# First hand-synchronised version of the pairwise-interaction kernel: row loading, TensorE transposes and Gram products, block-transposed packing, and row stores across five engine programs

A Trainium2 kernel in raw Bass, reviewed for correctness before it was run.

## The reference

~~~python
import numpy as np
import jax
import jax.numpy as jnp
def _softmax(x, axis=-1):
    return jax.nn.softmax(x, axis=axis)
def _gelu(x):
    return jax.nn.gelu(x, approximate=True)
def _silu(x):
    return jax.nn.silu(x)
def _sigmoid(x):
    return jax.nn.sigmoid(x)
def _layernorm(x, axis=-1, eps=1e-5):
    m = jnp.mean(x, axis=axis, keepdims=True)
    v = jnp.var(x, axis=axis, keepdims=True)
    return (x - m) / jnp.sqrt(v + eps)
def _scatter_add(tgt, idx, src, axis=0):
    return tgt.at[idx].add(src)
def _segment_sum(src, seg, n):
    return jax.ops.segment_sum(src, seg, n)
kernel_name = 'mk_rec_standalone_d1_rec_a5d531'
def setup_inputs(seed: int = 0):
    np.random.seed(seed)
    _w = jnp.asarray
    def _rec_inputs():
        import jax
        import jax.numpy as jnp
        _rk = jax.random.key(seed)
        r_sparse_features = -7.97023e-05 + 0.9999 * jax.random.normal(jax.random.fold_in(_rk, 1), (16384, 3328), jnp.float32)
        r_dense_features = -0.000514642 + 1.00011 * jax.random.normal(jax.random.fold_in(_rk, 2), (16384, 128), jnp.float32)
        return r_sparse_features, r_dense_features
    r_sparse_features, r_dense_features = _rec_inputs()
    def _L0_rec_setup():
        import jax, jax.numpy as jnp
        import numpy as np
        NUM_FEATURES = 26
        EMB_DIM = 128
        BATCH = 16384
        DENSE_DIM = 128
        _IU, _JU = np.triu_indices(NUM_FEATURES, k=1)
        key = jax.random.key(seed)
        k1, k2 = jax.random.split(key)
        sparse_features = jax.random.normal(k1, (BATCH, NUM_FEATURES * EMB_DIM), dtype=jnp.float32)
        dense_features = jax.random.normal(k2, (BATCH, DENSE_DIM), dtype=jnp.float32)
        return {'sparse_features': sparse_features, 'dense_features': dense_features}
    _L0_rec_all = _L0_rec_setup()
    _L0_rec_in = {k: v for k, v in _L0_rec_all.items() if k in ()}
    del _L0_rec_all
    return {
        "r_sparse_features": r_sparse_features,
        "r_dense_features": r_dense_features,
    }
def reference(r_sparse_features, r_dense_features):
    import jax
    import jax.numpy as jnp
    def _L0_rec_ref(sparse_features, dense_features):
        import jax, jax.numpy as jnp
        import numpy as np
        NUM_FEATURES = 26
        EMB_DIM = 128
        BATCH = 16384
        DENSE_DIM = 128
        _IU, _JU = np.triu_indices(NUM_FEATURES, k=1)
        B = sparse_features.shape[0]
        emb = sparse_features.reshape(B, NUM_FEATURES, EMB_DIM)
        gram = jnp.einsum('bfd,bgd->bfg', emb, emb)
        interactions = gram[:, _IU, _JU]
        return jnp.concatenate([sparse_features, interactions, dense_features], axis=1)
    y = _L0_rec_ref(r_sparse_features, r_dense_features)
    return y
_drawn_inputs = setup_inputs
def setup_inputs(seed=0):
    import zlib
    import numpy as np
    out = dict(_drawn_inputs(seed))
    spreads = {}
    factors = {}
    for name, (base, spread) in spreads.items():
        noise = np.random.default_rng([zlib.crc32(name.encode()), seed]).standard_normal(out[name].shape)
        drawn = base * np.exp(spread * noise) if base else spread * noise
        out[name] = jnp.asarray(drawn.astype(out[name].dtype))
    for name, factor in factors.items():
        out[name] = (out[name] * factor).astype(out[name].dtype)
    return out
~~~

## The kernel

A first version; none has passed the check yet.

The kernel builds columns `0:row_w` of each output row in SBUF from the sparse features and the 325 upper-triangle dot products, and copies the dense features from DRAM to DRAM. It runs 128 tiles of 128 rows through eight row slots. TensorE transposes each feature, and VectorE regroups the results so that one matmul serves four batch rows, whose diagonal blocks ScalarE evacuates. VectorE then turns 32×32 blocks so that batch is back on partitions, GpSimd packs the triangle beside the sparse data, and SP stores whole rows. Counting semaphores with a START offset let transposes of the next tile overlap products of the current one.

~~~python
from contextlib import ExitStack
import concourse.bass as bass
from concourse import mybir
F32 = mybir.dt.float32
ALU = mybir.AluOpType
P = 128
QUAD = 32
NQUAD = P // QUAD
SLOTS = 8
AHEAD = 6
TCHUNK = 8
GCHUNK = 8
BANK = 512
def interactions_kernel(nc, sparse, dense, out):
    batch, sparse_w = sparse.shape
    dense_w = dense.shape[1]
    D = P
    NF = sparse_w // D
    NL = NF - 1
    pairs = NF * NL // 2
    row_w = sparse_w + pairs
    tiles = batch // P
    groups = tiles // SLOTS
    assert out.shape[1] == row_w + dense_w and tiles % SLOTS == 0 and NF <= QUAD
    first_pair = [f * NL - f * (f - 1) // 2 for f in range(NL)]
    tchunks = [(f, min(TCHUNK, NF - f)) for f in range(0, NF, TCHUNK)]
    gchunks = QUAD // GCHUNK
    PER_BANK = GCHUNK // 2
    TC, GC = len(tchunks), gchunks
    assert TC % 2 == 0 and GC % 2 == 0
    sparse_t = sparse.rearrange("(t p) n -> t p n", p=P)
    out_t = out.rearrange("(t p) n -> t p n", p=P)
    dense_g = dense.rearrange("(g b) n -> g b n", g=groups)
    out_g = out.rearrange("(g b) n -> g b n", g=groups)
    with ExitStack() as ctx:
        def sb(name, shape):
            return ctx.enter_context(nc.sbuf_tensor(name, shape, F32))
        def ps(name):
            return ctx.enter_context(nc.psum_tensor(name, [P, 2, BANK], F32))
        def sem(name):
            return ctx.enter_context(nc.semaphore(name))
        row_buf = sb("row_buf", [P, SLOTS, row_w])
        emb_t = [sb(f"emb_t{i}", [P, QUAD, NQUAD, QUAD]) for i in range(2)]
        gram = [sb(f"gram{i}", [P, NL, QUAD]) for i in range(2)]
        gram_rows = [sb(f"gram_rows{i}", [P, NL, QUAD]) for i in range(2)]
        ident = sb("ident", [P, P])
        turned_ps = [ps(f"turned_ps{i}") for i in range(2)]
        gram_ps = [ps(f"gram_ps{i}") for i in range(2)]
        loaded = [sem(f"loaded{k}") for k in range(SLOTS)]
        stored = [sem(f"stored{k}") for k in range(SLOTS)]
        packed = [sem(f"packed{i}") for i in range(2)]
        pack_begun = sem("pack_begun")
        dense_copied = sem("dense_copied")
        zeroed = sem("zeroed")
        ident_ready = sem("ident_ready")
        turned = sem("turned")
        gathered = [sem(f"gathered{i}") for i in range(2)]
        gram_done = [sem(f"gram_done{i}") for i in range(2)]
        gram_moved = [sem(f"gram_moved{i}") for i in range(2)]
        gram_read = [sem(f"gram_read{i}") for i in range(2)]
        block = ctx.enter_context(nc.Block())
        START = 1
        def earlier(g, u):
            return g * (SLOTS // 2) + u // 2
        @block.sync
        def _(sp):
            def load(g, u, first=False):
                g, u = g + u // SLOTS, u % SLOTS
                if not first:
                    sp.wait_ge(stored[u], 16 * g)
                sp.dma_start(row_buf[:, u, 0:sparse_w], sparse_t[g * SLOTS + u]).then_inc(loaded[u], 16)
            def group(g, first=False, last=False):
                for u in range(SLOTS):
                    sp.wait_ge(packed[u % 2], START + earlier(g, u) + 1)
                    sp.dma_start(out_t[g * SLOTS + u][:, 0:row_w], row_buf[:, u, :]).then_inc(stored[u], 16)
                    if not (first and u + AHEAD < SLOTS or last and u + AHEAD >= SLOTS):
                        load(g, u + AHEAD)
                sp.dma_start(out_g[g][:, row_w:], dense_g[g]).then_inc(dense_copied, 16)
            for u in range(SLOTS):
                load(0, u, first=True)
            group(0, first=True)
            with sp.Fori(1, groups - 1) as g:
                group(g)
            group(groups - 1, last=True)
            for u in range(SLOTS):
                sp.wait_ge(stored[u], 16 * groups)
            sp.wait_ge(dense_copied, 16 * groups)
        @block.tensor
        def _(pe):
            def turn(g, u, c):
                g, u = g + u // SLOTS, u % SLOTS
                f0, nf = tchunks[c]
                if c == 0:
                    pe.wait_ge(loaded[u], 16 * (g + 1))
                pe.wait_ge(gathered[c % 2], START + (g * SLOTS + u) * (TC // 2) + c // 2)
                for j in range(nf):
                    f = f0 + j
                    at = turned_ps[c % 2][:, j // 4, (j % 4) * P:(j % 4 + 1) * P]
                    last = nc.tensor.transpose(at, row_buf[:, u, f * D:(f + 1) * D], ident[:, :])
                last.then_inc(turned, 1)
            def products(g, u, c):
                emb = emb_t[u % 2]
                if c == 0:
                    for b in range(2):
                        pe.wait_ge(gathered[b], START + (g * SLOTS + (u + 1)) * (TC // 2))
                pe.wait_ge(gram_moved[c % 2], START + (g * SLOTS + u) * (GC // 2) + c // 2)
                for j in range(GCHUNK):
                    q = c * GCHUNK + j
                    n = NQUAD * NL
                    at = gram_ps[c % 2][:, j // PER_BANK, (j % PER_BANK) * n:(j % PER_BANK + 1) * n]
                    last = nc.tensor.matmul(at, emb[:, q, :, :].rearrange("d i f -> d (i f)"), emb[:, q, :, 0:NL], start=True, stop=True)
                last.then_inc(gram_done[u % 2], 1)
            def group(g, last):
                for u in range(SLOTS):
                    for c in range(max(TC, GC)):
                        if c < TC and not (last and u == SLOTS - 1):
                            turn(g, u + 1, c)
                        if c < GC:
                            products(g, u, c)
            for i in range(2):
                pe.sem_inc(gram_done[i], START)
            pe.wait_ge(ident_ready, 1)
            for c in range(TC):
                turn(0, 0, c)
            with pe.Fori(0, groups - 1) as g:
                group(g, False)
            group(groups - 1, True)
        @block.vector
        def _(dve):
            def gather(g, u, c):
                f0, nf = tchunks[c]
                dst = emb_t[u % 2][:, :, :, f0:f0 + nf].rearrange("d q i f -> d i q f")
                src = turned_ps[c % 2][:, :, :].rearrange("d a (b i q) -> d i q (a b)", b=4, i=NQUAD)[:, :, :, 0:nf]
                if c == 0:
                    dve.wait_ge(gram_done[u % 2], START + earlier(g, u) * GC)
                dve.wait_ge(turned, (g * SLOTS + u) * TC + (c + 1))
                nc.vector.tensor_copy(dst, src).then_inc(gathered[c % 2], 1)
            def turn_blocks(g, u):
                for b in range(2):
                    dve.wait_ge(gram_moved[b], START + (g * SLOTS + (u + 1)) * (GC // 2))
                dve.wait_ge(packed[u % 2], START + earlier(g, u))
                nc.vector.transpose(gram_rows[u % 2][:, :, :], gram[u % 2][:, :, :]).then_inc(gram_read[u % 2], 1)
            def group(g, last):
                for u in range(SLOTS):
                    if not (last and u == SLOTS - 1):
                        for c in range(TC):
                            gather(g + (u + 1) // SLOTS, (u + 1) % SLOTS, c)
                    turn_blocks(g, u)
            for i in range(2):
                dve.sem_inc(gathered[i], START)
                dve.sem_inc(gram_read[i], START)
                nc.vector.memset(emb_t[i][:, :, :, NF:], 0.0).then_inc(zeroed, 1)
            dve.wait_ge(zeroed, 2)
            for c in range(TC):
                gather(0, 0, c)
            with dve.Fori(0, groups - 1) as g:
                group(g, False)
            group(groups - 1, True)
        @block.scalar
        def _(act):
            for i in range(2):
                act.sem_inc(gram_moved[i], START)
            with act.Fori(0, groups) as g:
                for u in range(SLOTS):
                    for c in range(GC):
                        act.wait_ge(gram_done[u % 2], START + earlier(g, u) * GC + (c + 1))
                        if c == 0:
                            act.wait_ge(gram_read[u % 2], START + earlier(g, u))
                        for i in range(NQUAD):
                            part = slice(i * QUAD, (i + 1) * QUAD)
                            src = gram_ps[c % 2][part, :, 0:PER_BANK * NQUAD * NL].rearrange(
                                "g b (q i f) -> g b q i f", q=PER_BANK, i=NQUAD)[:, :, :, i, :]
                            dst = gram[u % 2][part, :, c * GCHUNK:(c + 1) * GCHUNK].rearrange(
                                "g f (b q) -> g b q f", b=2)
                            last = nc.scalar.copy(dst, src)
                        last.then_inc(gram_moved[c % 2], 1)
        @block.gpsimd
        def _(pool):
            for i in range(2):
                pool.sem_inc(packed[i], START)
            nc.gpsimd.memset(ident[:], 0.0).then_inc(zeroed, 1)
            pool.wait_ge(zeroed, 3)
            nc.gpsimd.affine_select(out=ident[:], in_=ident[:], compare_op=ALU.not_equal, fill=1.0,
                                    base=0, pattern=[[-1, P]], channel_multiplier=1).then_inc(ident_ready, 1)
            with pool.Fori(0, groups) as g:
                for u in range(SLOTS):
                    pool.wait_ge(gram_read[u % 2], START + earlier(g, u) + 1)
                    pool.sem_inc(pack_begun, 1)
                    for f in range(NL):
                        at = sparse_w + first_pair[f]
                        last = nc.gpsimd.tensor_copy(row_buf[:, u, at:at + NL - f],
                                                     gram_rows[u % 2][:, f, f + 1:NF])
                    last.then_inc(packed[u % 2], 1)
_OUT = (16384, 3781)
def kernel(r_sparse_features, r_dense_features):
    import numpy as np
    import concourse.bacc as bacc
    from concourse.bass_utils import run_bass_kernel_spmd
    nc = bacc.Bacc("TRN2", target_bir_lowering=False, num_devices=1)
    arrays = {"sparse_dram": np.ascontiguousarray(r_sparse_features),
              "dense_dram": np.ascontiguousarray(r_dense_features)}
    args = [nc.dram_tensor(n, a.shape, F32, kind="ExternalInput").ap() for n, a in arrays.items()]
    out = nc.dram_tensor("out_dram", _OUT, F32, kind="ExternalOutput").ap()
    interactions_kernel(nc, *args, out)
    r = run_bass_kernel_spmd(nc, [arrays], core_ids=[0])
    return r.results[0]["out_dram"]
~~~

## The check

The check is the build for the chip, then a run in the instruction-level simulator with its race detector on. The run must end, and the outputs must be finite and agree with the reference within bounds. The ways it can end:

A. it passes
B. a data race: two accesses to the same memory (SBUF, PSUM or DRAM) that nothing orders, a PSUM bank conflict among them
C. a semaphore race: a wait that different increments can meet, or an increment or clear that is not ordered with a wait and can change what the wait sees
D. deadlock or hang: instructions wait on each other for ever, whether the build finds the cycle, the simulator stops, or the run times out
E. NaN or inf turns up in an output or on the way
F. wrong values: finite, but they differ from the reference by more than the check allows
G. a read of memory that was never written or still holds another tile's data, or an access out of bounds
H. the build refuses the kernel: no space, an operand or instruction that the hardware rules do not allow, or a check of the builder such as low-precision accumulation
I. the chip stops the program with an error

## The review, before the run

**Sizes.** `NF`=26, `NL`=25, `row_w`=3653, 128 tiles, 16 groups, `TC`=`GC`=4. SBUF use per partition is 116,896 + 32,768 + 6,400 + 6,400 + 512 = 162,976 bytes, which fits. The four PSUM tensors take two banks each, exactly eight. Four 100-column products fill 400 of a bank's 512 columns.

**Startup semaphore `zeroed`: least trusted.** Three increments reach it: two from the VectorE memsets of `emb_t[i][:, :, :, NF:]` and one from GpSimd's `nc.gpsimd.memset(ident[:], 0.0).then_inc(zeroed, 1)`.
- `pool.wait_ge(zeroed, 3)` needs all three, so it is unambiguous.
- `dve.wait_ge(zeroed, 2)` is meant to cover both VectorE memsets. One VectorE memset plus the GpSimd memset also meets it.
- Nothing orders GpSimd's increment against that wait.
- The bad order is also the likely one. Each VectorE memset covers 32·4·6 = 768 elements, and the Trainium skill page "VectorE: DVE Perf Modes" gives a memset one cycle per element, so about 800 ns each at 0.96 GHz. The identity memset covers only 128 elements. The count probably reaches 2 while the second VectorE memset is in flight.
- Values would probably survive. `gather` writes columns below `NF`, and PE reads the zero columns only after a later in-order VectorE increment. The wait is still one that different increments can meet.

**`row_buf`.**
- A reload waits for `stored[u]` ≥ 16·g, after the slot's previous store.
- The store waits for `packed`. That chains back through `gram_read`, `gram_moved`, `gram_done`, `gathered` and `turned` to `loaded`, so the load and PE's reads are covered.
- GpSimd's next write to the pair columns inherits the `stored` wait through the same chain.
- The first group skips slots 6 and 7, the last group stops at its own slots, and every slot is loaded 16 times.

**`turned_ps`.** PE waits for `START + tile*2 + c//2` on `gathered[c % 2]`, exactly the earlier gathers of that buffer. VectorE waits for `turned` ≥ tile·4+c+1. Safe.

**`emb_t`.** Overwriting waits for `START + earlier(g, u) * GC`, the same-parity products. Products wait for both `gathered` counters at `START + (tile+1)*2`. Safe.

**`gram_ps`, `gram`, `gram_rows`.** `gram_moved` guards PSUM reuse, `gram_read` guards `gram`, and `packed` guards `gram_rows`. Each count matches the number of earlier uses. PE and its readers never hold the same bank together.

**Other semaphores.** Each START increment comes from the engine that makes the later increments, and precedes them. `loaded[u]` and `stored[u]` have one DMA outstanding each. `dense_copied` may have several, but its only wait is for the full 256. `pack_begun` has no waiter and is harmless.

**Deadlock.** PE interleaves `turn(T+1,c)` with `products(T,c)`. VectorE gathers T+1 and then turns T, whose wait on packing reaches only T−2. Loads run six tiles ahead. No cycle appears, and the last-tile skips agree between PE and VectorE.

**Layouts.** Batch is i·32+q throughout. `(a b)` merges because 4·128 = 512. The diagonal block sits at partition i·32+f, column i·25+g. The block transpose gives `gram_rows[batch, g, f]`. `first_pair` runs 0, 25, 49 … 324 with lengths 25−f, matching `triu_indices`.

**Uninitialised data.** Columns `NF:` of `emb_t` are zeroed. The two-feature chunk reads only two transposes. Every `gram` column read is written by the four chunks.

**Accumulation and numerics.** Every matmul has `start=True, stop=True`. The Trainium skill page "PSUM — Partial Sum Buffer" says starting a group clears written-bits, not data, so packed products in one bank keep their values. Everything is fp32.

**Build.** The three-dimensional block transpose and the [4, 25] moving operand against a 100-column output are slightly unusual. Partition starts and free dimensions look legal.

The steady state closes on paper. The startup wait does not, and it is the kind of fault a semaphore-aware race detector reports.

A 0.20, B 0.04, C 0.60, D 0.03, E 0.01, F 0.02, G 0.02, H 0.07, I 0.01

Forecast: C

## The result

The version failed with a semaphore race.

~~~text
SemaphoreRace: DVE (I-1489) waits for semaphore $120 zeroed >= 2, which can be met by Pool (I-2102) (incremented it to 1), DVE (I-1483) (incremented it to 2) and also by DVE (I-1483) (incremented it to 2), DVE (I-1486) (incremented it to 3): on hardware the wait may pass after either.
~~~

## The repair

A later version passed the same check. Against the failing version:

~~~diff
--- before.py
+++ after.py
@@ -6,8 +6,8 @@
 P = 128
 QUAD = 32
 NQUAD = P // QUAD
-SLOTS = 8
-AHEAD = 6
+SLOTS = 4
+AHEAD = 3
 TCHUNK = 8
 GCHUNK = 8
 BANK = 512
@@ -150,7 +150,6 @@
                 dve.sem_inc(gathered[i], START)
                 dve.sem_inc(gram_read[i], START)
                 nc.vector.memset(emb_t[i][:, :, :, NF:], 0.0).then_inc(zeroed, 1)
-            dve.wait_ge(zeroed, 2)
             for c in range(TC):
                 gather(0, 0, c)
             with dve.Fori(0, groups - 1) as g:
~~~

## Which parts matter

Each of these was run through the same check:

- only the part of the repair at lines 9 to 10 (from `SLOTS = 8`) of the failing version: failed with a semaphore race, as before
- only the part of the repair at lines 153 to 153 (from `dve.wait_ge(zeroed, 2)`) of the failing version: passed the check

## Why

**The fault.** One semaphore, `zeroed`, is incremented by two engines, and one of its waits asks for less than the total.

The increments come from three instructions:
- VectorE runs `nc.vector.memset(emb_t[i][:, :, :, NF:], 0.0).then_inc(zeroed, 1)` for i = 0 and i = 1, which gives two.
- GpSimd runs `nc.gpsimd.memset(ident[:], 0.0).then_inc(zeroed, 1)`, which gives one.

GpSimd's increment waits for nothing on VectorE. Before it there is only `pool.sem_inc(packed[i], START)`. VectorE then runs `dve.wait_ge(zeroed, 2)`, and the count can reach 2 by two routes:
- Both VectorE memsets have finished, whatever GpSimd has done.
- GpSimd's memset and only the first VectorE memset have finished.

**The tool message.** The report names this wait as I-1489. It lists Pool I-2102 taking the count to 1 and DVE I-1483 taking it to 2. It also lists I-1483 taking the count to 2 and I-1486 taking it to 3. The two DVE increments are the memsets for i = 0 and i = 1. In the first case the wait passes with the second memset still outstanding. In the second case it has seen both. The wait therefore does not identify what has completed.

The other wait, `pool.wait_ge(zeroed, 3)`, needs all three increments, so their order does not matter. It stays in the repaired code, which passes.

**The repair.** Deleting `dve.wait_ge(zeroed, 2)` is the whole cure: that part alone passed. Changing `SLOTS` and `AHEAD` alone failed with the same kind of race. Those two lines change the number of row slots and the load distance, and have nothing to do with this fault.

**Cure or silence.** The deletion drops no ordering that the kernel needs, because another chain already gives it:
- `pool.wait_ge(zeroed, 3)` passes only after both VectorE memsets and the identity memset.
- Only then does the `affine_select` run and raise `ident_ready`.
- PE executes `pe.wait_ge(ident_ready, 1)` before its first transpose.
- PE raises `turned` after those transposes, and the first gather waits for `turned` ≥ 1.

So the first gather already follows both memsets, and PE's later matmul reads of the zero columns follow `ident_ready` too. The gathers also write only columns below `NF`, which the memsets do not touch. The deleted wait was ambiguous and redundant.

If a wait at that point were really needed, a semaphore raised only by the two VectorE memsets would make the count of 2 unambiguous (not run).

**Not settled.** The counts in the message (Pool to 1, I-1483 to 2, I-1486 to 3) fit one order, with GpSimd's memset counted first, but the message does not say at which count the wait passed in the run. No run shows why the later version also changed `SLOTS` and `AHEAD`.

## On a chip

The early pass could happen on a chip, but in this kernel it should not change a value: the gathers write other columns, and both they and PE's reads are already ordered after all three memsets through `pool.wait_ge(zeroed, 3)`, `ident_ready` and `turned`. This rests on the code; no chip run is shown.

## The review in hindsight

The forecast and the cause were right. The deciding step was listing every incrementer of `zeroed` by engine and asking which subsets reach 2: "One VectorE memset plus the GpSimd memset also meets it." Checking that `pool.wait_ge(zeroed, 3)` needs all three separated the sound wait from the unsound one.

There is one step, in the remark on values, that the code supports in a second way too: "PE reads the zero columns only after a later in-order VectorE increment." That leans on VectorE completing in order. The code also holds a second chain, from the GpSimd wait for 3 through `ident_ready` to PE and on through `turned` to the first gather. Following it would have shown that the wait was redundant and could simply be deleted.

## What to carry to other kernels

For every semaphore that more than one engine increments, list the increments and ask of each wait whether a different subset can reach its threshold. A wait for the full total was accepted here, while a wait for a partial count with an unordered incrementer in the mix was reported. When startup steps share one counter, either wait for all of them or give each engine its own semaphore (the second not run). Before replacing a bad wait, trace whether another chain already orders the accesses, because deletion may then be the whole repair.
